# A change to a kernel

A Trainium2 kernel in raw Bass. Each change is traced through the code before it is run; then its result is given, and at the end why.

## The inputs

From the reference program:

~~~python
kernel_name = 'mk_conv_preact_d4_conv_nchw16_r2_52a106'
~~~

The reference program's inputs, by name, type and shape:

~~~text
x: float32 [8, 16, 64, 64]
L0_conv_W: float32 [4, 4, 48, 48, 3, 3]
L0_conv_b: float32 [4, 4, 48]
L1_conv_weight: float32 [16, 16, 3, 3]
L2_conv_base_weight: float32 [16, 16, 9, 9]
L2_conv_spline_weight: float32 [16, 16, 9, 9, 8]
L2_conv_spline_scaler: float32 [16, 16, 9, 9]
L2_conv_bias_weight: float32 [16]
L3_conv_combinator: float32 [16, 144]
L3_conv_bias: float32 [16]
~~~

## The kernel

This version passes the check below. Parts that the changes do not touch are left out, as marked.

~~~python
from contextlib import ExitStack
import numpy as np
import concourse.bass as bass
from concourse import mybir
P = 128
C = 16
WD = 64
HT = 64
PIX = 512
B = 8
K3 = 3
NG = 3
KC = K3 * C
TAPS = 9
TRIPLE = 3
HALO = 2 * C
YI = 8
YB = 8
# ... lines 19 to 24 stand in the diff
CB_COLUMNS = 48
GROUP = 4
KAN_SETS = 2
ROUNDS = KAN_SETS * B
PAIRS = 5
RQ = 16
RX = 32
RW = RX + 1
TS = RQ * RW
EVEN = (RQ + 1) * RW
PATCH = EVEN + TS
HOFF = EVEN
SEG = 1 + EVEN + TS
LEAD = 1 + TS
HALF = B // 2
PIECE = 2 * SEG
SLOTS_K = 4
SLOTS_F = 3
SLOTS_S = 3
SLOTS_O = 4
STORE_LAG = 4
SLOTS_1 = 3
SSLOT = 2 * SEG + 1
TOP = 1 + EVEN
EXT = TS + 2 * RW
FSLOT = 2 * EVEN + 2 * TS + 2 * (EXT + TS)
RIGHT, UP, DOWN = range(3)
GN_EPS = 1e-5
class Cell:
    def __init__(self, k, n_in, outs):
        self.k, self.n_in, self.outs = k, n_in, outs
        self.m = len(outs)
        self.kind = f"{n_in}{self.m}"
# ... lines 58 to 60 left out
        self.in_rows = 4 * C if n_in == 1 else P
        self.stores = 0 if outs[0][1] is None else {3: 1, 2: 2, 1: 4}[self.m]
        self.halves = 2 if self.kind == "33" else 1
def lattice():
    cells = []
    for col in range(4):
        for row in range(4):
            k = col * 4 + row
            n_in = 1 if col == 0 else 2 if row in (0, 3) else 3
# ... lines 70 to 78 left out
            cells.append(Cell(k, n_in, outs))
# ... lines 80 to 130 left out
def build(nc, x, l0w, l0b, l1w, l2base, l2spline, l2scale, l2bias, l3w, l3bias, consts, out):
# ... lines 132 to 137 left out
    for cell in cells:
# ... lines 139 to 145 left out
    for cell in cells:
# ... lines 147 to 150 left out
        else:
            shape = (2, 4, cell.n_in, C, columns) if cell.m == 3 else (2, 2, cell.n_in, C, 2, columns)
            TP[cell.k] = [nc.dram_tensor(f"taps{cell.k}", shape, F32, kind="Internal").ap()]
    TPK = nc.dram_tensor("taps_kan", (2, 2, KC, FEATS * 4 * C), F32, kind="Internal").ap()
    pieces_before, chunks_before, stores_before = [0], [0], [0]
    for cell in cells:
        stores_before.append(stores_before[-1] + cell.stores)
        for b in range(B):
            pieces_before.append(pieces_before[-1] + cell.pieces)
            chunks_before.append(chunks_before[-1] + cell.chunks)
    TOTP, TOTCH = pieces_before[-1], chunks_before[-1]
    halves_before, copied_before, last_user, user = [0], [0], [], {}
    for s in range(STEPS):
        cell = cells[s // B]
        halves = [(halves_before[s] + i) % SLOTS_K for i in range(cell.halves)]
        last_user.append(max((user[q] for q in halves if q in user), default=None))
        user.update((q, s) for q in halves)
        halves_before.append(halves_before[s] + cell.halves)
        copied_before.append(copied_before[s] + (cell.pieces if COPIES[cell.kind] else 0))
    def piece_step(i):
        return max(s for s in range(STEPS) if pieces_before[s] <= i)
    def chunks_to(i):
        s = piece_step(i)
        return chunks_before[s] + cells[s // B].chunks * (i - pieces_before[s] + 1) // cells[s // B].pieces
# ... lines 175 to 180 left out
    X_SPLITS = {divmod(k * B + b + 5, B): image for (k, b), image in X_LOADS.items()}
    TURNS = ["cell0", "cell1"] + [TURN_STEPS[step] for step in sorted(TURN_STEPS)]
# ... lines 183 to 197 left out
    with ctx:
        def sb(name, shape, dt=F32):
            return ctx.enter_context(nc.sbuf_tensor(name, shape, dt))
        def sem(name):
            return ctx.enter_context(nc.semaphore(name))
        X = sb("X", [P, B, PIX])
        S = sb("S", [P, SLOTS_K * PIECE + SLOTS_S * SSLOT])
# ... lines 205 to 240 left out
        ST = flat[:, SLOTS_K * PIECE:SLOTS_K * PIECE + SLOTS_S * SSLOT].rearrange("p (z f) -> p z f", z=SLOTS_S)
# ... lines 242 to 273 left out
        def l3_slot(b):
            return L3S[max(0, b - B + 3)]
        PB = [ctx.enter_context(nc.psum_tensor(f"PB{i}", [P, 512], F32)) for i in range(8)]
        OUT_BANK = PB[0:2]
        SPLINE_BANK = (PB[5], PB[6], PB[0])
        RING_BANK = PB[3:7]
        LAST_BANK = PB[3:5]
        BIAS_BANK = PB[0]
        STAT_BANK = (PB[7], PB[2])
        TR_BANK = PB[7]
# ... lines 284 to 304 left out
        image_stored = [sem(f"image_stored{b}") for b in range(B)]
        input_stored = [sem(f"input_stored{i}") for i in range(3)]
        image_loaded = [sem(f"image_loaded{q}") for q in range(SLOTS_K)]
# ... lines 308 to 310 left out
        w1_loaded, w2_loaded, w3_loaded = sem("w1_loaded"), sem("w2_loaded"), sem("w3_loaded")
        mv_ready = sem("mv_ready")
        group_ready = sem("group_ready")
        nv_ready = sem("nv_ready")
        pool_norm = sem("pool_norm")
        norm_ready = sem("norm_ready")
        xn_act, xn_dve = sem("xn_act"), sem("xn_dve")
        dve_step = sem("dve_step")
        hi_ready = sem("hi_ready")
        lo_ready = sem("lo_ready")
        raw_read = sem("raw_read")
        out_done = sem("out_done")
        evac_done = sem("evac_done")
        added = [sem(f"added{blk}") for blk in range(3)]
        turned = sem("turned")
        turned_hi = sem("turned_hi")
        turned_lo = sem("turned_lo")
        l1_ns, l1_hi, l1_lo, l1_done = sem("l1_ns"), sem("l1_hi"), sem("l1_lo"), sem("l1_done")
        l1_halo = [sem(f"l1_halo{z}") for z in range(SLOTS_1)]
        l3_ns, l3_hi, l3_lo, l3_done = sem("l3_ns"), sem("l3_hi"), sem("l3_lo"), sem("l3_done")
        l3_halo = [sem(f"l3_halo{z}") for z in range(3)]
        k_ns = sem("k_ns")
        kan_u = sem("kan_u")
        kan_a2, kan_v2 = sem("kan_a2"), sem("kan_v2")
        near, far, feat_ready = sem("near"), sem("far"), sem("feat_ready")
        feat_hi, feat_lo = sem("feat_hi"), sem("feat_lo")
        tanh_ready, silu_ready = sem("tanh_ready"), sem("silu_ready")
        silu_hi, silu_lo = sem("silu_hi"), sem("silu_lo")
        edge_ready, edge_step, edge_done = sem("edge_ready"), sem("edge_step"), sem("edge_done")
        tile_used = sem("tile_used")
        halo_rows = [sem(f"halo_rows{r}") for r in range(KAN_SETS + 1)]
# ... lines 342 to 347 stand in the diff
        def raw_slot(s):
            first = halves_before[s] % SLOTS_K * PIECE
            return flat[:, first:first + cells[s // B].halves * PIECE]
        def raw_view(s, h):
            cell, raw = cells[s // B], raw_slot(s)
            if cell.kind == "33":
                return raw.rearrange("p (t f) -> p t f", t=4)[:, :, h * HOFF:h * HOFF + LEAD]
            return raw[0:cell.in_rows, 0:COLUMNS[cell.kind]]
        def piece_view(s, h, part):
            cell, slot = cells[s // B], (pieces_before[s] + h) % SLOTS_F
            first = part * (PATCH if cell.kind == "21" else PIECE)
            to = FZ[0:cell.in_rows, slot, first:first + COLUMNS[cell.kind]]
            return to.rearrange("p (t f) -> p t f", t=4) if cell.kind == "33" else to
        def xn_rows(r, s, h):
            at = r * PIECE + s * (SEG + 1) + h * EVEN
            return wide(XN[:, at:at + TS])[:, :, 0:RX]
        def channel_rows(r, s, h):
            return XC.rearrange("p (q h r w s) -> p h r s q w", h=2, r=2, w=RX, s=2)[:, h, r, s]
        def row_halves(b, s):
            return OT[:, b % 2].rearrange("p y (w s) -> p s y w", s=2)[:, s]
        XN_ORDER = [(r, s, h) for r in range(2) for s in range(2) for h in range(2)]
        def staged(s):
            return ST[:, s % SLOTS_S]
        def target_row(p, b, o, r):
            if p is None:
                return r * B * C + b * C
            m = cells[p].m
            return first_row[p] + b * m * HALO + (r * m + o if m < 3 else 2 * o + r) * C
        def source_row(k, g, b, r):
            p, o = source_of[k, g]
            return target_row(p, b, o, r)
        def row_loads(rows, k, g, b):
            even, odd = (source_row(k, g, b, r) for r in range(2))
            if odd == even + C:
                yield rows[C:3 * C], LAT[even:even + HALO]
            else:
                yield rows[C:2 * C], LAT[even:even + C]
                yield rows[2 * C:3 * C], LAT[odd:odd + C]
            top, bottom = (rows[row * C:(row + 1) * C].rearrange("c (s f) -> c s f", s=2) for row in (0, 3))
            even, odd = (LAT[first:first + C].rearrange("c (s f) -> c s f", s=2) for first in (even, odd))
            yield top[:, :, 0:LEAD], odd[:, :, TS:TS + LEAD]
            yield top[:, :, HOFF:HOFF + LEAD], odd[:, :, 0:LEAD]
            yield bottom[:, :, 0:LEAD], even[:, :, HOFF:HOFF + LEAD]
            yield bottom[:, :, HOFF:HOFF + LEAD], even[:, :, RW:RW + LEAD]
        def patch_loads(even_rows, odd_rows, k, g, b):
            even, odd = (LATS[2 * first:2 * first + HALO] for first in (source_row(k, g, b, r) for r in range(2)))
# ... lines 394 to 403 stand in the diff
                else:
                    even, odd = (raw[(r * n + g % 2) * HALO:(r * n + g % 2 + 1) * HALO, t * PATCH:(t + 1) * PATCH]
                                 for r in range(2))
                    yield from patch_loads(even, odd, k, g, b)
        def output_stores(s):
            k, b = divmod(s, B)
            cell, st = cells[k], staged(s)
            if cell.m == 3:
                first = target_row(k, b, 0, 0)
                yield LAT[first:first + 3 * HALO], st[0:3 * HALO, 1:1 + 2 * SEG]
            elif cell.m == 2:
                first = target_row(k, b, 0, 0)
                for s2 in range(2):
                    yield (LAT[first:first + 4 * C, s2 * SEG:(s2 + 1) * SEG],
                           st[s2 * 4 * C:(s2 + 1) * 4 * C, 1 - s2:1 - s2 + SEG])
            else:
                yield from image_store(k, b, st)
        def input_stores(i):
            rows = slice(INPUT_PARTS[i] * C, INPUT_PARTS[i + 1] * C)
            for r in range(2):
                yield LAT[r * P + rows.start:r * P + rows.stop], XN[rows, r * PIECE:(r + 1) * PIECE]
        def image_store(p, b, st):
            first = target_row(p, b, 0, 0)
            dst = LAT[first:first + HALO]
            for s in range(2):
                for h in range(2):
                    rows = s * 4 * C + h * HALO
                    if h == 0:
                        yield dst[:, s * SEG:s * SEG + EVEN + s], st[rows:rows + HALO, 1 - s:TOP]
                    else:
                        yield dst[:, s * SEG + EVEN + s:(s + 1) * SEG], st[rows:rows + HALO, 1:2 + TS - s]
        loads_after, loaded = [], [0] * SLOTS_K
        for s in range(STEPS):
            loaded[halves_before[s] % SLOTS_K] += dma_total(input_loads(s))
            loads_after.append(loaded[halves_before[s] % SLOTS_K])
        def taps_shape(name):
# ... lines 440 to 444 left out
            if cell.m == 3:
                return cell.n_in * C, 720, 0, 9, 80, C, KC
            if cell.m == 2:
                return cell.n_in * C, 800, 1, K3, 160, HALO, 3 * HALO
            return cell.n_in * C, 720, 1, K3, 144, KC, KC
# ... lines 450 to 456 left out
        def tap_stores(name):
# ... lines 458 to 464 left out
            for part in range(2):
                for v in range(4):
                    first = 0
                    for tp in TP[cell.k]:
# ... lines 469 to 474 left out
                        elif cell.m == 2:
                            r, s = divmod(v, 2)
# ... lines 477 to 479 left out
                        else:
                            r, s = divmod(v, 2)
# ... lines 482 to 484 left out
        def cell_spread(cell):
# ... lines 486 to 490 left out
            if cell.m == 3:
                if cell.n_in == 3:
# ... lines 493 to 495 left out
                at, g = (576, 2) if cell.n_in == 3 else (0, 0)
# ... lines 497 to 513 left out
            else:
# ... lines 515 to 518 left out
                if cell.n_in == 3:
# ... lines 520 to 566 left out
        for par in range(2):
            n = 0
            for cell in cells[2 - par::2]:
                n += dma_total(cell_spread(cell))
                w_after[cell.k] = n
        W2_DMAS = sum(dma_total(kan_spread(what)) for what in range(3))
        def started(b):
            return 0 if b == 0 else 3 + 5 * (b - 1)
        def used(b, what):
            if what in ("halo0", "halo1"):
                return started(b + 1) + (2, 3)[what == "halo1"] - (1 if b == B - 1 else 0)
            return started(b) + (1 if what == "group0" else (2, 3)[what == "group1"] + (2 if b else 0))
        def group_halos(g):
            for odd in range(2):
                own = GROUP_TILES[g][:, odd].rearrange("p t a f -> p (t a) f")
                halo = halo_pair(g)[odd * 4 * C:(odd + 1) * 4 * C].rearrange("p t a f -> p (t a) f")
                yield from image_halos(own, halo)
        def circular_halos(z):
            for side, y in enumerate((3, 0)):
                for s in range(2):
                    rows = slice(s * 4 * C + y * C, s * 4 * C + (y + 1) * C)
                    to = slice(side * HALO + s * C, side * HALO + (s + 1) * C)
                    yield (F1[to, z, :, EXT:EXT + TS].bitcast(F32),
                           F1[rows, z, :, 2 * RW * side:2 * RW * side + TS].bitcast(F32))
        def image_halos(own, halo):
            for side, y in enumerate((3, 0)):
                for s in range(2):
                    src = own[s * 4 * C + y * C:s * 4 * C + (y + 1) * C].bitcast(F32)
                    dst = halo[side * HALO + s * C:side * HALO + (s + 1) * C].bitcast(F32)
                    if side == 0:
                        yield dst[:, :, RW:TS], src[:, :, 0:TS - RW]
# ... lines 598 to 604 stand in the diff
            for y in range(4):
                yield out[b].rearrange("c (q r) w -> r c q w", r=4)[y], OT[y * C:(y + 1) * C, b % 2]
        @block.sync
        def _(sp):
            xc, n = x.rearrange("b c h w -> (b c) (h w)"), HT * WD // XPARTS
            for i in range(XPARTS):
                sp.dma_start(XC[:, i * n:(i + 1) * n], xc[:, i * n:(i + 1) * n]).then_inc(channel_loaded[i], 16)
            def load_taps(k):
                sp.dma_start(RAW[k % 2][:, :], l0w[k // 4, k % 4].rearrange("o i k d -> o (i k d)"))\
                  .then_inc(raw_loaded[k % 2], 16)
            sp.dma_start(RAW_ONE[0][:, :], l1w.rearrange("o i k d -> o (i k d)")).then_inc(single_loaded, 16)
            sp.dma_start(RAW_ONE[1][:, :], l3w).then_inc(single_loaded, 16)
            sp.wait_ge(turned, TURN_AT["cell0"])
            load_taps(2)
            sp.wait_ge(tp_stored, tp_after["cell0"])
            for dst, src in cell_spread(cells[0]):
                sp.dma_start(dst, src).then_inc(w0_loaded, 16)
            sp.wait_ge(xn_act, 1)
            sp.wait_ge(xn_dve, 1)
            for i in range(2):
                for dst, src in input_stores(i):
                    sp.dma_start(dst, src).then_inc(input_stored[i], 16)
            def l1_halos(j):
                z = j % SLOTS_1
                sp.wait_ge(l1_lo, j + 1)
                for dst, src in circular_halos(z):
                    sp.dma_start(dst, src).then_inc(l1_halo[z], 16)
            def store_outputs(s):
                if ACT_STORED <= s // B < NC - 1:
                    sp.wait_ge(evac_done, chunks_before[s + 1])
                    for dst, src in output_stores(s):
                        sp.dma_start(dst, src).then_inc(image_stored[s % B], 16)
            for s in range(STEPS):
                k, b = divmod(s, B)
                q, before = halves_before[s] % SLOTS_K, last_user[s]
                if s == 0:
                    sp.wait_ge(kr_clear, 1)
                if before is not None and COPIES[cells[before // B].kind]:
                    sp.wait_ge(raw_read, copied_before[before + 1])
                elif before is not None:
                    sp.wait_ge(lo_ready, pieces_before[before + 1])
                if k == 0 and b == 2:
                    for dst, src in input_stores(2):
                        sp.dma_start(dst, src).then_inc(input_stored[2], 16)
                if k == 0:
                    sp.wait_ge(input_stored[b // 2 if b < 4 else 2], 2 * 16)
                if s == 2:
# ... lines 652 to 658 stand in the diff
                if (k, b) in RAW_STEPS:
                    sp.wait_ge(turned, TURN_AT[f"cell{RAW_STEPS[k, b] - 2}"])
                    load_taps(RAW_STEPS[k, b])
            for j in range(B):
                l1_halos(j)
            def l3_halos(b):
                slot = l3_slot(b)
                sp.wait_ge(l3_lo, b + 1)
                for dst, src in image_halos(slot[:, 0], slot[:, 1]):
                    sp.dma_start(dst, src).then_inc(l3_halo[max(0, b - B + 3)], 16)
            for b in range(B):
                if b >= 3:
                    sp.wait_ge(l3_clear, 1)
                    l3_halos(b - 3)
                for g in range(KAN_SETS):
                    if b:
                        sp.wait_ge(tile_used, used(b - 1, f"halo{g}"))
                    else:
                        sp.wait_ge(edge_done, g + 1)
                    if g == 1:
                        sp.wait_ge(silu_lo, b + 1)
                        for dst, src in image_halos(feature(BASES), halo_tile(PAIRS - 1)[0:4 * C]):
                            sp.dma_start(dst, src).then_inc(halo_rows[KAN_SETS], 16)
                    sp.wait_ge(feat_lo, KAN_SETS * b + g + 1)
                    for dst, src in group_halos(g):
                        sp.dma_start(dst, src).then_inc(halo_rows[g], 16)
# ... lines 685 to 691 stand in the diff
                    sp.dma_start(dst, src).then_inc(stored[b % 2], 16)
            for b in range(B - 2, B):
                sp.wait_ge(stored[b % 2], sync_stores(b))
        @block.gpsimd
        def _(pool):
            pool.memset(TWOS[:, :], 2.0)
            pool.memset(NHALF[:, :], -0.5).then_inc(pool_const, 1)
            pool.memset(flat[:, 0:2 * PIECE], 0.0).then_inc(kr_clear, 1)
            pool.memset(ST[:, :, :], 0.0).then_inc(st_clear, 1)
            pool.wait_ge(pool_const, 1)
            def load_x(b):
                xv = x.rearrange("b c (q r) w -> b r c q w", r=4)
                if b >= 2:
                    pool.wait_ge(x_split, b - 1)
                    pool.wait_ge(x_split_act, b - 1)
                for y in range(4):
                    pool.dma_start(OT[y * C:(y + 1) * C, b % 2], xv[b, y]).then_inc(x_loaded[b % 2], 16)
            def norm(par, images, n):
                pool.wait_ge(nv_ready, n)
                pool.tensor_tensor(RS[:, images], VE[:, par], NHALF[:, par], ALU.pow).then_inc(pool_norm, 1)
                pool.wait_ge(pool_norm, n)
                pool.tensor_tensor(NBI[:, images], GM[:, par, 0], RS[:, images], ALU.mult).then_inc(norm_ready, 1)
            def norm_event(blk, b):
                n = EVENT_AT[blk, b]
                norm(slice(n % B, n % B + 1), slice(b, b + 1), n)
            def clear_taps(name):
                n = TURN_AT[name]
                before = TURNS[n - 2]
                if before in ("circular", "conv"):
                    loaded, to = (w1_loaded, W1) if before == "circular" else (w3_loaded, W3)
                    pool.wait_ge(loaded, dma_total(single_spread(to)))
                pool.wait_ge(tp_stored, tp_after[before])
# ... lines 724 to 729 left out
            def spread_cell(k, b, parts):
                if b == 0:
                    pool.wait_ge(tp_stored, tp_after[f"cell{k}"])
                dmas = list(cell_spread(cells[k]))
                for dst, src in dmas[share(len(dmas), b, parts):share(len(dmas), b + 1, parts)]:
                    pool.dma_start(dst, src).then_inc(w_loaded[k % 2], 16)
            def spread_single(name, b):
# ... lines 737 to 740 left out
                dmas = list(single_spread(to))
# ... lines 742 to 756 left out
            def load_kan(groups):
                for g in groups:
# ... lines 759 to 784 left out
            def kan_mask(groups):
                pool.wait_ge(pool_step, 18)
                kan = KAN[:, :, :].rearrange("o q (k c) -> o (q k) c", c=C)
                for g in groups:
# ... lines 789 to 793 left out
            def spread_kan(what, b, parts):
# ... lines 795 to 797 left out
                dmas = list(kan_spread(what))
# ... lines 799 to 804 left out
            for s in range(STEPS):
                k, b = divmod(s, B)
# ... lines 807 to 868 left out
                for side in range(2):
                    row = halo_pair(g).rearrange("p t a f -> p (t a) f")[:, :, side * (RQ - 1) * RW:][:, :, 0:RW]
                    value = EDGE_ROW[:, 2 * g:2 * g + 2].rearrange("p t (a f) -> p (t a) f", f=1)
                    pool.tensor_copy(row, value.broadcast_to([P, 4, RW])).then_inc(edge_step, 1)
                    pool.wait_ge(edge_step, 2 * g + side + 1)
            pool.wait_ge(edge_ready, 1)
            pool.wait_ge(l1_done, 6)
            edge_rows(0)
            pool.tensor_copy(NHALF[:, 0:1], NHALF[:, 1:2]).then_inc(edge_done, 1)
            pool.wait_ge(l1_done, B)
            pool.wait_ge(tp_stored, tp_after[TURNS[-1]])
            pool.wait_ge(w3_loaded, dma_total(single_spread(W3)))
            edge_rows(1)
            pool.memset(NS3, 0.0).then_inc(edge_done, 1)
            norm_event(1, 5)
            norm_event(1, 6)
            norm_event(1, 7)
            def out_part(b, dmas):
                pool.wait_ge(out_staged, b + 1)
                for dst, src in dmas:
                    pool.dma_start(dst, src).then_inc(stored_pool[b % 2], 16)
            for b in range(B - 2):
                norm_event(2, b)
                if 1 <= b < B - 3:
                    out_part(b - 1, out_dmas(b - 1))
            norm_event(2, B - 2)
            pool.wait_ge(tile_used, used(B - 1, "group0"))
            pool.wait_ge(halo_rows[0], B * 8 * 16)
            for i in range(2):
                last = pool.memset(L3S[1 + i][:, 1].bitcast(F32), 0.0)
            last.then_inc(l3_clear, 1)
# ... lines 900 to 906 stand in the diff
        def _(act):
            act.dma_start(RAW[0][:, :], l0w[0, 0].rearrange("o i k d -> o (i k d)")).then_inc(raw_loaded[0], 16)
            act.dma_start(IDF[:, :], consts[0:NG * C, P:P + NG * C]).then_inc(idf_loaded, 16)
            act.dma_start(CB[:, :], consts[:, P + NG * C:P + NG * C + CB_COLUMNS]).then_inc(const_loaded, 16)
            act.dma_start(G[:, :], consts[:, 0:P]).then_inc(const_loaded, 16)
            act.dma_start(RAW[1][:, :], l0w[0, 1].rearrange("o i k d -> o (i k d)")).then_inc(raw_loaded[1], 16)
            act.dma_start(BN_IN[:, :], l0b.rearrange("a r (g c) -> (a r g) c", c=C)).then_inc(bias_loaded, 16)
            act.dma_start(OB_IN[0:1, :], l2bias.rearrange("(a c) -> a c", a=1)).then_inc(bias_loaded, 16)
            act.dma_start(OB_IN[1:2, :], l3bias.rearrange("(a c) -> a c", a=1)).then_inc(bias_loaded, 16)
            def turned_hi_part(name):
                n = TURN_AT[name]
                act.wait_ge(wt_clear, n)
                act.wait_ge(turned, n)
                act.activation(taps_view(name, 0), turned_view(name), ACT.Copy).then_inc(turned_hi, 1)
            def normalise(dst, src, b, rows=slice(0, P)):
                return act.activation(dst, src, ACT.Identity, bias=NBI[rows, b:b + 1], scale=RS[rows, b:b + 1])
            def skewed(dst, b):
                for s in range(2):
                    rows = slice(s * 4 * C, (s + 1) * 4 * C)
                    last = normalise(wide(dst)[rows, :, s:s + RX], pixels(X[rows, b]), b, rows)
                return last
            def split_hi(s, h):
                i = pieces_before[s] + h
                if h == 0:
                    act.wait_ge(image_loaded[halves_before[s] % SLOTS_K], loads_after[s])
                if i >= SLOTS_F:
                    act.wait_ge(out_done, chunks_to(i - SLOTS_F))
                act.activation(piece_view(s, h, 0), raw_view(s, h), ACT.Copy).then_inc(hi_ready, 1)
            def evacuate(s, chunks):
                k, b = divmod(s, B)
# ... lines 937 to 947 left out
                if j >= 2:
                    act.wait_ge(l1_lo, j - 1)
                skewed(ns, j)
                for s in range(2):
                    rows = slice(s * 4 * C, (s + 1) * 4 * C)
                    to, source = (RX, 0) if s == 0 else (0, RX - 1)
                    last = normalise(wide(ns)[rows, :, to:to + 1], pixels(X[rows, j])[:, :, source:source + 1], j, rows)
                last.then_inc(l1_ns, 1)
                act.wait_ge(l1_ns, j + 1)
                if j >= SLOTS_1:
                    act.wait_ge(l1_done, j - SLOTS_1 + 1)
                act.activation(F1[:, z, 0, 0:RW], ns[:, TS - RW:TS], ACT.Copy)
                act.activation(F1[:, z, 0, RW + TS:EXT], ns[:, 0:RW], ACT.Copy)
                act.activation(F1_OWN[:, z, 0], ns, ACT.Copy).then_inc(l1_hi, 1)
            turned_hi_part("cell0")
            act.wait_ge(norm_ready, 1)
            act.wait_ge(xn_clear, 1)
            for r, s, h in XN_ORDER[0::2]:
                last = normalise(xn_rows(r, s, h), channel_rows(r, s, h), 0)
            last.then_inc(xn_act, 1)
            turned_hi_part("cell1")
            for i in range(2):
                split_hi(piece_step(i), i - pieces_before[piece_step(i)])
            act.wait_ge(st_clear, 1)
            act.wait_ge(bias_ready, 1)
            for s in range(STEPS):
                k, b = divmod(s, B)
                cell = cells[k]
                if s >= SLOTS_S and (s - SLOTS_S) // B < NC - 1:
                    z = s - SLOTS_S
# ... lines 978 to 983 stand in the diff
                    if ahead < TOTP:
                        split_hi(piece_step(ahead), ahead - pieces_before[piece_step(ahead)])
                    if h == 0 and 0 < s <= ACT_STORED * B:
                        act.wait_ge(evac_done, chunks_before[s])
                        for dst, src in output_stores(s - 1):
                            act.dma_start(dst, src).then_inc(image_stored[(s - 1) % B], 16)
                    evacuate(s, range(h * part, (h + 1) * part))
                if (k, b) in TURN_STEPS:
                    turned_hi_part(TURN_STEPS[k, b])
                if (k, b) in X_SPLITS:
                    image = X_SPLITS[k, b]
                    act.wait_ge(x_loaded[image % 2], 4 * 16 * (image // 2 + 1))
                    act.wait_ge(xn_dve, 1)
                    act.activation(pixels(X[4 * C:P, image]), row_halves(image, 1), ACT.Copy).then_inc(x_split_act, 1)
                if k == NC - 1 and b >= 2:
                    l1_rows(b - 2)
            def kan_image(b):
                act.wait_ge(norm_ready, EVENT_AT[1, b])
                if b >= 2:
                    act.wait_ge(silu_ready, b - 1)
                skewed(NS[b % 2], b).then_inc(k_ns, 1)
                act.wait_ge(k_ns, b + 1)
            def hats(n):
                b, g = divmod(n, KAN_SETS)
                if n >= 2:
                    act.wait_ge(near, n - 1)
                    act.wait_ge(far, n - 1)
                for j in range(GROUP):
                    t = g * GROUP + j % 2 * 2 + j // 2
                    last = act.activation(AA[n % 2][:, j * TS:(j + 1) * TS], NS[b % 2], ACT.Abs, scale=2.5,
                                          bias=CB[:, t:t + 1])
                last.then_inc(kan_u, 1)
                act.wait_ge(kan_u, n + 1)
                if n >= 2:
                    act.wait_ge(feat_ready, n - 1)
                if n == 1:
                    act.wait_ge(added[0], B)
                act.activation(A2[n % 2], AA[n % 2], ACT.Square, scale=3.0 ** 0.5).then_inc(kan_a2, 1)
                if n >= 2:
                    act.wait_ge(feat_lo, n - 1)
                act.activation(U2[n % 2], AA[n % 2], ACT.Square, scale=-1.0, bias=TWOS[:, 0:1]).then_inc(kan_v2, 1)
            def feature_hi(n):
                b, g = divmod(n, KAN_SETS)
# ... lines 1027 to 1036 left out
            def l3_rows(b):
                act.wait_ge(norm_ready, EVENT_AT[2, b])
                if b:
                    act.wait_ge(l3_lo, b)
# ... lines 1041 to 1044 left out
                act.activation(l3_slot(b)[:, 0, 0], NS3, ACT.Copy).then_inc(l3_hi, 1)
            act.wait_ge(ns_clear, 1)
            act.wait_ge(lo_ready, TOTP)
            kan_image(0)
            hats(0)
            l1_rows(B - 2)
            l1_rows(B - 1)
            feature_hi(0)
            for n in range(ROUNDS):
                b, g = divmod(n, KAN_SETS)
                if n >= 2:
                    feature_hi(n - 1)
                if g == 0:
                    if b:
                        act.wait_ge(silu_lo, b)
                    act.activation(SILU, NS[b % 2], ACT.Silu).then_inc(silu_ready, 1)
                else:
                    act.wait_ge(silu_ready, b + 1)
                    if b:
                        act.wait_ge(tile_used, used(b - 1, "silu"))
                        act.wait_ge(halo_rows[KAN_SETS], b * 64)
                    act.activation(FR[:, 2, 0, 0], SILU, ACT.Copy).then_inc(silu_hi, 1)
                    if b + 1 < B:
                        kan_image(b + 1)
                if n + 1 < ROUNDS:
                    hats(n + 1)
                if g == 0 and b == 3:
                    act.wait_ge(edge_done, 2)
                if g == 0 and b >= 3:
                    l3_rows(b - 3)
            feature_hi(ROUNDS - 1)
            for b in range(B - 3, B):
# ... lines 1077 to 1082 stand in the diff
            nc.vector.memset(WT[:, :, :].bitcast(F32), 0.0).then_inc(wt_clear, 1)
            nc.vector.memset(XN, 0.0).then_inc(xn_clear, 1)
            def clear_weights():
                for first in (960, 2016, 2496, 2976):
                    nc.vector.memset(WA[4 * C:P, first:first + 96].bitcast(F32), 0.0)
                nc.vector.memset(FZ[:, :, 2 * PIECE:FSLOT].bitcast(F32), 0.0)
                nc.vector.memset(W1[4 * C:P, :, 2:4].bitcast(F32), 0.0)
                nc.vector.memset(W3[:, :, :, :].bitcast(F32), 0.0).then_inc(wa_clear, 1)
            def turned_lo_part(name):
                dve.wait_ge(turned_hi, TURN_AT[name])
                nc.vector.tensor_tensor(taps_view(name, 1), turned_view(name), taps_view(name, 0).bitcast(F32),
                                        ALU.subtract).then_inc(turned_lo, 1)
            def squares(cols):
                m, v = MV[:, cols, 0], MV[:, cols, 1]
                nc.vector.tensor_tensor(NV[:, cols], m, m, ALU.mult).then_inc(dve_step, 1)
                dve.wait_ge(dve_step, next(steps))
                nc.vector.scalar_tensor_tensor(v, v, GN_EPS, NV[:, cols], ALU.add, ALU.add).then_inc(mv_ready, 1)
            def group_stats(cols, n, scale=-1.0):
                dve.wait_ge(group_ready, n)
                g = GM[:, cols, :].rearrange("p b a -> p (b a)")
                nc.vector.tensor_scalar(g, STAT_BANK[n % 2][:, 2 * cols.start:2 * cols.stop], scale, None, ALU.mult)\
                    .then_inc(dve_step, 1)
                dve.wait_ge(dve_step, next(steps))
                m, v = GM[:, cols, 0], GM[:, cols, 1]
                nc.vector.tensor_tensor(NV[:, cols], m, m, ALU.mult).then_inc(dve_step, 1)
                dve.wait_ge(dve_step, next(steps))
                nc.vector.scalar_tensor_tensor(VE[:, cols], NV[:, cols], -1.0, v, ALU.mult, ALU.subtract)\
                    .then_inc(nv_ready, 1)
            def image_stats(blk, b):
                par = EVENT_AT[blk, b] % B
                nc.vector.bn_stats(STATS[:, par], X[:, b]).then_inc(dve_step, 1)
# ... lines 1114 to 1195 left out
            def split_lo(i):
                s = piece_step(i)
                cell, h = cells[s // B], i - pieces_before[s]
                slot = i % SLOTS_F
# ... lines 1200 to 1214 left out
                for part, to, source, n in COPIES[cell.kind]:
                    last = nc.vector.tensor_copy(FP[4 * C:P, slot, part, to:to + n],
                                                 FP[0:4 * C, slot, 0, source:source + n])
                last.then_inc(lo_ready, 1)
# ... lines 1219 to 1232 left out
            for s in range(STEPS):
                k, b = divmod(s, B)
                for ahead in range(pieces_before[s] + 2, min(pieces_before[s + 1] + 2, TOTP)):
# ... lines 1236 to 1267 left out
            def l3_split_lo(b):
                dve.wait_ge(l3_hi, b + 1)
                slot = l3_slot(b)
                nc.vector.tensor_tensor(slot[:, 0, 1], NS3, slot[:, 0, 0].bitcast(F32), ALU.subtract).then_inc(l3_lo, 1)
            def last_update(b):
# ... lines 1273 to 1282 left out
                last.then_inc(out_staged, 1)
# ... lines 1284 to 1323 left out
            for n in range(1, ROUNDS):
                b, g = divmod(n, KAN_SETS)
# ... lines 1326 to 1359 left out
        def _(pe):
# ... lines 1361 to 1369 left out
            def turn(name):
# ... lines 1371 to 1380 left out
                elif name in ("circular", "conv"):
# ... lines 1382 to 1384 left out
                    for q in range(TAPS):
                        ky, kx = divmod(q, K3)
# ... lines 1387 to 1389 left out
                else:
# ... lines 1391 to 1394 left out
                    groups = [g for g, _, _ in cell.outs]
                    step = groups[1] - groups[0] if cell.m > 1 else 1
                    pick = IDF[:, :].rearrange("o (g c) -> o g c", c=C)[:, groups[0]:groups[-1] + 1:step]
                    for q in range(TAPS):
                        ky, kx = divmod(q, K3)
# ... lines 1400 to 1405 left out
                        last = nc.tensor.matmul(to, raw[:, q, 0:cell.n_in * C], pick, start=True, stop=True)
# ... lines 1407 to 1416 left out
            def cell_step(s):
                k, b = divmod(s, B)
# ... lines 1419 to 1424 left out
                for p in range(cell.pieces):
                    i = pieces_before[s] + p
                    pe.wait_ge(hi_ready, i + 1)
                    pe.wait_ge(lo_ready, i + 1)
                    for c in range(per_piece):
# ... lines 1430 to 1433 left out
                        h, parity = (c, 0) if cell.m < 3 else divmod(c, 2)
# ... lines 1435 to 1466 left out
            def keep_warm(bank, n):
                for i in range(n):
                    nc.tensor.matmul(bank[:, :], W3[:, 0, 0], W3[:, 0].rearrange("p t m -> p (t m)"),
                                     start=True, stop=True)
            keep_warm(PB[2], 14)
            for s in range(STEPS):
                k, b = divmod(s, B)
                if b == 0 and k in (1, 5):
                    keep_warm(PB[2], 10 if k == 1 else 18)
# ... lines 1476 to 1495 left out
            keep_warm(PB[3], 24)
            l1_step(B - 2)
            group_means(1, 4)
            keep_warm(PB[3], 4)
# ... lines 1500 to 1508 left out
            def l3_step(b):
                z = max(0, b - B + 3)
                pe.wait_ge(l3_lo, b + 1)
                pe.wait_ge(l3_halo[z], 4 * 16 * (b + 1 if z == 0 else 1))
                if b >= 2:
                    pe.wait_ge(out_staged, b - 1)
                single_step(LAST_BANK[b % 2], W3, l3_slot(b)[:, 0], l3_slot(b)[:, 1]).then_inc(l3_done, 1)
# ... lines 1516 to 1524 left out
            for b in range(B):
                bank = SPLINE_BANK[b % 3]
                if b >= 2:
                    group_means(2, b - 2)
                if b == 2:
                    pe.wait_ge(added[1], B - 1)
                if b >= 3:
                    pe.wait_ge(added[2], b - 2)
                for g in range(KAN_SETS):
                    pe.wait_ge(feat_hi, KAN_SETS * b + g + 1)
                    pe.wait_ge(feat_lo, KAN_SETS * b + g + 1)
                    todo = [(own_weights(t, dx), at_shift(feature(t), P, dx))
                            for t in range(GROUP * g, GROUP * (g + 1)) for dx in range(2)]
                    products(bank, todo, g == 0, False).then_inc(tile_used, 1)
                    if g == 0:
                        if b < 2:
                            group_means(1, (5, 7)[b])
                        if b == 1:
                            pe.wait_ge(edge_done, 2)
                        if b:
                            halo_steps(b - 1, 0)
                            halo_steps(b - 1, 1)
                        pe.wait_ge(silu_hi, b + 1)
                        pe.wait_ge(silu_lo, b + 1)
                        todo = [(own_weights(BASES, dx), at_shift(feature(BASES), P, dx)) for dx in range(2)]
                        products(bank, todo, False, False).then_inc(tile_used, 1)
                        if b >= 3:
                            l3_step(b - 3)
                if b == 0:
                    group_means(1, 6)
                    keep_warm(PB[3], 16)
            group_means(2, B - 2)
            halo_steps(B - 1, 0)
            halo_steps(B - 1, 1)
# ... lines 1559 to 1564 stand in the diff
def shape_constants():
    n_sel = TRIPLE * P + NG * 3 * HALO
    c = np.zeros((P, P + NG * C + CB_COLUMNS + n_sel), np.float32)
    ch = np.arange(P) % C
    c[:, 0:P] = (ch[:, None] // 2 == ch[None, :] // 2) / 16.0
    c[0:NG * C, P:P + NG * C] = np.eye(NG * C)
    at = P + NG * C
    for i in range(BASES):
        c[:, at + i] = 3.5 - i
    for t in range(3):
        c[:, at + BASES + t] = 3.5 - (3 * t + np.arange(P) // HALO)
    for side in range(2):
        c[:, at + BASES + 3 + side] = np.arange(P) // C % 2 == side
    for j in range(YI):
        c[:, at + BASES + 5 + j] = np.abs(np.arange(P) // C - j) <= 1
    for g in range(C // NJ):
        c[:, at + BASES + 5 + YI + g] = np.arange(P) // C == g
    for o in range(C):
        c[:, at + BASES + 5 + 2 * YI + o] = ch == o
    at += CB_COLUMNS
    ky, k_c = np.arange(KC) // C, np.arange(KC) % C
    for j in range(YI):
        s = at + j % TRIPLE * P
        c[0:KC, s:s + P] += (np.arange(P) // C == j + ky[:, None] - 1) & (ch == k_c[:, None])
    rows = np.arange(3 * HALO)
    for g in range(NG):
        s = at + TRIPLE * P + g * 3 * HALO
        c[0:KC, s:s + 3 * HALO] = ((rows // HALO == g) & (ky[:, None] == 2 * (rows // C % 2))
                                   & (rows % C == k_c[:, None]))
    return c
def kernel(**inputs):
# ... lines 1596 to 1610 left out
~~~

## The check

Each version is built for the chip and then run in the instruction-level simulator with its race detector on. The run must end, and the outputs must be finite and agree with the reference within bounds. A version can fail by a data race, a semaphore race, a deadlock, NaN or inf, wrong values, a read of memory that it has not written, or a refusal by the build. The simulator fills memory that was never written with NaN and refuses most reads of bytes that still belong to an earlier tile.

## Change 1, to the kernel above

~~~diff
--- before.py
+++ after.py
@@ -19,6 +19,8 @@
 XPARTS = 4
 INPUT_PARTS = (0, 2, 4, 8)
 ACT_STORED = 5
+SHARED_LOAD = 9 * 8
+ACT_HALOS = 2
 BASES = 8
 NJ = 2
 FEATS = BASES + 1
@@ -342,6 +344,7 @@
         out_staged = sem("out_staged")
         stored = [sem("stored0"), sem("stored1")]
         stored_pool = [sem("stored_pool0"), sem("stored_pool1")]
+        stored_act = sem("stored_act")
         block = ctx.enter_context(nc.Block())
         def dma_total(dmas):
             return 16 * len(list(dmas))
@@ -394,10 +397,10 @@
             yield even_rows, even[:, 0:PATCH]
             yield odd_rows[:, 0:EVEN], odd[:, TS:PATCH]
             yield odd_rows[:, EVEN:PATCH], odd[:, 0:TS]
-        def input_loads(s):
+        def input_loads(s, groups=None):
             k, b = divmod(s, B)
             cell, raw = cells[k], raw_slot(s)
-            for g in range(cell.n_in):
+            for g in groups or range(cell.n_in):
                 t, n = g // 2, min(cell.n_in, 2) if g < 2 else 1
                 if cell.m == 3:
                     yield from row_loads(raw[g % 2 * 4 * C:(g % 2 + 1) * 4 * C, t * PIECE:(t + 1) * PIECE], k, g, b)
@@ -598,7 +601,7 @@
                     else:
                         yield dst[:, :, 0:TS - RW], src[:, :, RW:TS]
         def pool_stores(b):
-            return 16 * sum(4 if i < B - 3 else 2 for i in range(b % 2, b + 1, 2))
+            return 16 * sum(4 if i < B - 3 else 2 if i < B - 1 else 1 for i in range(b % 2, b + 1, 2))
         def sync_stores(b):
             return 16 * sum(0 if i < B - 3 else 2 for i in range(b % 2, b + 1, 2))
         def out_dmas(b):
@@ -652,7 +655,7 @@
                     sp.wait_ge(input_stored[2], 2 * 16)
                 else:
                     sp.wait_ge(image_stored[b], 16 * stores_before[k])
-                for dst, src in input_loads(s):
+                for dst, src in input_loads(s, (0, 1) if s == SHARED_LOAD else None):
                     sp.dma_start(dst, src).then_inc(image_loaded[q], 16)
                 if s >= STORE_LAG:
                     store_outputs(s - STORE_LAG)
@@ -685,7 +688,10 @@
             l3_halos(B - 3)
             sp.wait_ge(l3_clear, 2)
             l3_halos(B - 2)
-            l3_halos(B - 1)
+            sp.wait_ge(l3_lo, B)
+            slot = l3_slot(B - 1)
+            for dst, src in list(image_halos(slot[:, 0], slot[:, 1]))[ACT_HALOS:]:
+                sp.dma_start(dst, src).then_inc(l3_halo[2], 16)
             for b in range(B - 3, B):
                 sp.wait_ge(out_staged, b + 1)
                 for dst, src in list(out_dmas(b))[0:2]:
@@ -900,7 +906,7 @@
             out_part(B - 4, out_dmas(B - 4))
             norm_event(2, B - 1)
             for b in range(B - 3, B):
-                out_part(b, list(out_dmas(b))[2:4])
+                out_part(b, list(out_dmas(b))[2 if b < B - 1 else 3:4])
             for b in range(B - 2, B):
                 pool.wait_ge(stored_pool[b % 2], pool_stores(b))
         @block.scalar
@@ -978,6 +984,12 @@
                     act.wait_ge(image_stored[z % B], 16 * stores_before[z // B + 1])
                 elif s >= SLOTS_S:
                     act.wait_ge(added[0], (s - SLOTS_S) % B + 1)
+                if s == SHARED_LOAD - 2:
+                    later, before = divmod(SHARED_LOAD, B), last_user[SHARED_LOAD]
+                    act.wait_ge(lo_ready, pieces_before[before + 1])
+                    act.wait_ge(image_stored[later[1]], 16 * stores_before[later[0]])
+                    for dst, src in input_loads(SHARED_LOAD, (2,)):
+                        act.dma_start(dst, src).then_inc(image_loaded[halves_before[SHARED_LOAD] % SLOTS_K], 16)
                 part = cell.chunks // cell.pieces
                 for h in range(cell.pieces):
                     ahead = pieces_before[s] + h + 2
@@ -1077,6 +1089,13 @@
                 if b == B - 2:
                     act.wait_ge(l3_clear, 2)
                 l3_rows(b)
+            act.wait_ge(l3_lo, B)
+            slot = l3_slot(B - 1)
+            for dst, src in list(image_halos(slot[:, 0], slot[:, 1]))[0:ACT_HALOS]:
+                act.dma_start(dst, src).then_inc(l3_halo[2], 16)
+            act.wait_ge(out_staged, B)
+            act.dma_start(*list(out_dmas(B - 1))[2]).then_inc(stored_act, 16)
+            act.wait_ge(stored_act, 16)
         @block.vector
         def _(dve):
             steps = iter(range(1, 10000))
@@ -1559,6 +1578,7 @@
             l3_step(B - 3)
             group_means(2, B - 1)
             l3_step(B - 2)
+            keep_warm(PB[5], 20)
             l3_step(B - 1)
 _INS = ["x", "L0_conv_W", "L0_conv_b", "L1_conv_weight", "L2_conv_base_weight", "L2_conv_spline_weight",
         "L2_conv_spline_scaler", "L2_conv_bias_weight", "L3_conv_combinator", "L3_conv_bias"]
~~~

### Trace

1. Hunks in order.
 - Constants: `SHARED_LOAD = 72`, `ACT_HALOS = 2`.
 - New semaphore `stored_act`.
 - `input_loads(s, groups=None)` may yield only some input groups.
 - `pool_stores(b)` counts 1 DMA, not 2, for image 7.
 - sync, step 72: only groups (0, 1), into `image_loaded[q]`.
 - sync, end: DMAs 2 and 3 of the last L3 halo, into `l3_halo[2]`.
 - gpsimd, end: only DMA 3 of output image 7.
 - scalar, s == 70: group 2 of step 72, into the same `image_loaded` semaphore.
 - scalar, end: halo DMAs 0 and 1 of image 7, then output DMA 2 with `stored_act`.
 - tensor: `keep_warm(PB[5], 20)` before `l3_step(B - 1)`.

2. Which slots does step 72 use? k = 9, b = 0: column 2, row 1, so `n_in` = 3. The output lists are left out; `halves` is 2 only for kind "33". Taking cells 5, 6, 9, 10 as "33" and the others before 9 as single, `halves_before` is 32 at s=32, 40 at 40, 72 at 56, 80 at 64, 88 at 72. So q = 0 with slots 0 and 1. Steps 64 to 71 use slots 0,1,2,3,0,1,2,3, so `last_user[72]` = 69. The new code takes slot and user from the same tables, so other kinds would only move these numbers; `last_user` must stay below 70 for the wait to be reachable comfortably, and here it does.

3. Can the scalar queue's early write hit raw bytes still in use? It waits `lo_ready >= pieces_before[70]`, meaning every piece through step 69 has had its low part made. `split_lo` is the vector reader of raw data, and it follows `hi_ready`, hence the scalar reader too. Sync chooses `raw_read` instead for kinds with copies; `lo_ready` comes from the last copy of that piece, at or after the read. Lines 1200 to 1214 are left out, but the wait is the later of the two events. Group 2 has t = 1, rows 0:64, columns PIECE:2*PIECE of the slot pair, while groups 0 and 1 fill t = 0. The two queues write disjoint bytes.

4. Is the source ready? The wait is `image_stored[0] >= 16 * stores_before[9]`, the same one sync makes at k = 9, b = 0. It is the total for cells 0 to 8 of image 0, and cell 9's own stores of image 0 cannot start before step 72 is computed. So the total cannot be reached with a substitute increment.

5. Could these waits hang? At the top of s=70 the scalar loop has issued `split_hi` through piece `pieces_before[70] + 1`, so every piece of step 69 has its high part coming. The vector loop makes low parts two pieces ahead; those pieces belong to its step 69 or earlier and need no evacuation from step 70. The latest store needed is s=64, issued by sync at step 68 after `evac_done` for step 64, already evacuated. Sync at 68 needs only low parts of step 64 and stores of cell 7. No edge leads back to scalar step 70.

6. Does `image_loaded[0]` now take increments that another wait could accept? The previous wait on it is for step 68. That wait precedes the low part of step 68, which precedes the scalar DMA through `lo_ready`. Sync's own step 72 loads are behind the same `lo_ready` value. `loads_after[72]` counts the unsplit `input_loads(72)`, which equals groups 0, 1 plus 2, so the waiter needs every DMA from both queues in full. The next load on that semaphore is step 74 (halves 92), behind the `raw_read` of step 72. This satisfies the Trainium skill's DMA page, which warns about in-flight DMAs sharing a semaphore: only the full total is waited for.

7. L3 halo of image 7. `image_halos` yields four DMAs: side 0 with s 0, 1, then side 1 with s 0, 1. Scalar takes the first two, sync the last two: 4 * 16 = 64 on `l3_halo[2]`, and `l3_step(7)` waits z = 2 for 64. Only image 7 maps to z = 2. Source: `l3_lo >= 8` follows the vector subtraction, which itself waited `l3_hi`; both parts are complete, including the scalar engine's own write. Destination: Pool clears `L3S[1]` and `L3S[2]` halos before `l3_clear`. Is the scalar queue behind that clear? It waits `l3_clear, 2` at b = B - 2, earlier on its own queue. Sync waits `l3_clear, 1` before b=3 ends, while Pool's increment needs `tile_used` of image 7, so Pool's is the second of the two. The clear is therefore ordered before the new writes.

8. Sync's reworked lines: `sp.wait_ge(l3_lo, B)` replaces the wait formerly inside `l3_halos(B - 1)`; none is lost.

9. Output image 7 has DMAs 0, 1 (sync), 2 (scalar), 3 (Pool): each once. `[2 if b < B - 1 else 3:4]` parses as start 2 or 3, stop 4. `pool_stores(7)` covers i = 1, 3, 5, 7: 4 + 4 + 2 + 1 = 11; Pool issues 4, 4, 2, 1 on `stored_pool[1]`. `pool_stores(6)`: 4 + 4 + 4 + 2 = 14, unchanged. Any reuse wait on an `OT` slot concerns image 5 or earlier, also unchanged. Scalar waits `out_staged >= 8` before reading `OT` and then `stored_act >= 16`. Its halo DMAs are issued before that wait, so image 7 can be computed; no cycle.

10. `keep_warm(PB[5], 20)`: does someone still read bank 5? `SPLINE_BANK[b % 3]` gives PB[5] to images 0, 3, 6; image 7 has PB[6]. L3 images use PB[3] and PB[4], the statistics PB[7] and PB[2]. The PSUM page of the Trainium skill makes a matmul write against a reader in one bank an error, so image 6's evacuation has to be finished. `group_means(2, B - 2)` and `group_means(2, B - 1)` come earlier on the tensor queue; they take statistics of X after the KAN update of images 6 and 7. The body of `group_means` is left out, yet the statistics cannot be right without following that update, which reads PB[5].

11. Operands of the new matmuls: the same function already runs on whole banks, and W3 holds final weights since `l3_step(0)`. Nothing reads PB[5] afterwards, and `start=True` makes old contents irrelevant. PB[4] for `l3_step(7)` is untouched.

12. One extra semaphore against the 256 on the core, of which some are reserved: the printed names stay below that. The new DMAs are plain same-dtype transfers, legal from the scalar queue.

13. Weighing: no fault was found. The riskiest access is the scalar load into slot 1 two steps early, closed by `act.wait_ge(lo_ready, pieces_before[before + 1])`; next is PB[5], closed by `group_means(2, B - 1)` standing before it, with its wait unseen. The forecast is a pass.

Verdict before the run: it passes the check (chance of passing: 88 in 100).

### Result

The version passed the check. It also gave the right result on a Trainium2 chip.

## Why change 1 passed

A near version deadlocked:

~~~text
DeadlockException: Deadlock detected!
simulate(): machine quiescent with 10 timeline(s) still parked — deadlock:
  Core 0: ACT waits for SP, SP waits for DVE, DVE waits for ACT.
  Core 0: ACT is stuck at I-3725 (EventSemaphore, just before kernel.py:940): image_loaded0 (Sem141) is 3328 and must be >= 3424. SP I-888 (DMACopy, kernel.py:659) would add 16, but comes 1 instruction after I-887, where SP is stuck; 189 more instructions would add to it.
[cut]
~~~

From that version to this one:

~~~diff
--- before.py
+++ after.py
@@ -985,4 +985,10 @@
                 elif s >= SLOTS_S:
                     act.wait_ge(added[0], (s - SLOTS_S) % B + 1)
+                if s == SHARED_LOAD - 2:
+                    later, before = divmod(SHARED_LOAD, B), last_user[SHARED_LOAD]
+                    act.wait_ge(lo_ready, pieces_before[before + 1])
+                    act.wait_ge(image_stored[later[1]], 16 * stores_before[later[0]])
+                    for dst, src in input_loads(SHARED_LOAD, (2,)):
+                        act.dma_start(dst, src).then_inc(image_loaded[halves_before[SHARED_LOAD] % SLOTS_K], 16)
                 part = cell.chunks // cell.pieces
                 for h in range(cell.pieces):
@@ -995,10 +1001,4 @@
                             act.dma_start(dst, src).then_inc(image_stored[(s - 1) % B], 16)
                     evacuate(s, range(h * part, (h + 1) * part))
-                if s == SHARED_LOAD - 2:
-                    later, before = divmod(SHARED_LOAD, B), last_user[SHARED_LOAD]
-                    act.wait_ge(lo_ready, pieces_before[before + 1])
-                    act.wait_ge(image_stored[later[1]], 16 * stores_before[later[0]])
-                    for dst, src in input_loads(SHARED_LOAD, (2,)):
-                        act.dma_start(dst, src).then_inc(image_loaded[halves_before[SHARED_LOAD] % SLOTS_K], 16)
                 if (k, b) in TURN_STEPS:
                     turned_hi_part(TURN_STEPS[k, b])
~~~

The riskiest point is where the scalar queue issues group 2 of step 72. That queue also consumes it: `split_hi` waits `image_loaded[halves_before[s] % SLOTS_K]` for `loads_after[s]`, which counts all three groups. Its calls run two pieces ahead (`ahead = pieces_before[s] + h + 2`). If the steps of cell 8 have one piece each, as the message implies (the count is left out), scalar step 70 itself calls `split_hi` for step 72.

This version places the group 2 loads under `if s == SHARED_LOAD - 2` before the `for h in range(cell.pieces)` loop, so they are issued before that wait. The near version put the same block after the loop. There ACT stopped with `image_loaded0` at 3328 of 3424. The missing 96 is six DMAs of 16, likely the six that `row_loads` yields for group 2 when the two rows are not adjacent. SP's I-888 is then likely the first load of step 74, held behind the `raw_read` of step 72, which DVE cannot give without ACT's `hi_ready`.

The rule comes from the code and the message: a queue must issue its own share of a load before it waits for the full count. The two waits ahead of the moved loads need only work up to step 69 and the store of step 64, so they can be met at the top of step 70.

The trace in hindsight. The forecast was right. Step 5 decided it by tracing the waits ahead of the new loads and finding them reachable at the top of step 70. It omitted the other half: with one piece per step, step 70's own `split_hi` needs those loads, so their place before the loop matters; step 13 therefore credits the `lo_ready` wait instead. Step 2's slot count gives q = 0, which the message's `image_loaded0` fits. Step 2 assumed the cell kinds, step 6 took sync's wait for step 72 to be on `lo_ready` although `COPIES` is left out and could make it `raw_read`, step 10 rested on the left-out body of `group_means`, and step 7 inferred a first `l3_clear` increment not printed. The pass, and the right result on the chip, leave no fault seen in those places.

To carry over. When part of a load moves to the queue that also waits for the whole load, check that the part is issued before the first wait on it, counting any look-ahead in the loop.
